# A change to a kernel

A Trainium2 kernel in Tile. Each change is traced through the code before it is run; then its result is given, and at the end why.

## The inputs

The reference program's inputs, by name, type and shape:

~~~text
x: float32 [16, 48, 48, 96]
L0_conv_in_proj_w: float32 [384, 96]
L0_conv_conv_w: float32 [3, 3, 1, 192]
L0_conv_conv_b: float32 [192]
L0_conv_x_proj_w: float32 [4, 38, 192]
L0_conv_dt_proj_w: float32 [4, 192, 6]
L0_conv_dt_proj_b: float32 [4, 192]
L0_conv_A_log: float32 [4, 192, 16]
L0_conv_Ds: float32 [4, 192]
L0_conv_out_proj_w: float32 [96, 192]
L0_conv_e1_w: float32 [384, 192]
L0_conv_e1_b: float32 [384]
L0_conv_bn1_g: float32 [384]
L0_conv_bn1_b: float32 [384]
L0_conv_bn1_m: float32 [384]
L0_conv_bn1_v: float32 [384]
L0_conv_e2_w: float32 [3, 3, 1, 384]
L0_conv_e2_b: float32 [384]
L0_conv_bn2_g: float32 [384]
L0_conv_bn2_b: float32 [384]
L0_conv_bn2_m: float32 [384]
L0_conv_bn2_v: float32 [384]
L0_conv_e3_w: float32 [96, 384]
L0_conv_e3_b: float32 [96]
L0_conv_se1_w: float32 [48, 96]
L0_conv_se1_b: float32 [48]
L0_conv_se2_w: float32 [96, 48]
L0_conv_se2_b: float32 [96]
L0_ffn_W1: float32 [384, 96]
L0_ffn_b1: float32 [384]
L0_ffn_W2: float32 [96, 384]
L0_ffn_b2: float32 [96]
L1_conv_in_proj_w: float32 [384, 96]
L1_conv_conv_w: float32 [192, 1, 3, 3]
L1_conv_conv_b: float32 [192]
L1_conv_x_proj_w: float32 [4, 38, 192]
L1_conv_dt_proj_w: float32 [4, 192, 6]
L1_conv_dt_proj_b: float32 [4, 192]
L1_conv_A_logs: float32 [768, 16]
L1_conv_Ds: float32 [768]
L1_conv_out_norm_g: float32 [192]
L1_conv_out_norm_b: float32 [192]
L1_conv_out_proj_w: float32 [96, 192]
L1_ffn_W1: float32 [384, 96]
L1_ffn_b1: float32 [384]
L1_ffn_W2: float32 [96, 384]
L1_ffn_b2: float32 [96]
~~~

## The kernel

This version passes the check below.

~~~python
import collections
import inspect
import itertools
from contextlib import ExitStack
import numpy as np
import concourse.bass as bass
import concourse.tile as tile
from concourse import mybir
from concourse._compat import with_exitstack
from concourse.masks import make_identity
F32 = mybir.dt.float32
F16 = mybir.dt.float16
F8 = mybir.dt.float8e5
AF = mybir.ActivationFunctionType
ALU = mybir.AluOpType
AX = mybir.AxisListType
NB = 16
HW = 48
L = HW * HW
DM = 96
DI = 192
NS = 16
DR = 6
NT = L // 128
HID = 384
PW = HW + 2
SUB = 384
CH = 2 * SUB
NCH = L // CH
ND = 32
NG = 4
GROUPS = NS // NG
STEPS = 2 * NCH * 12 * GROUPS
SPARE = 1.0
_P = np.arange(128)
KK = np.stack([np.zeros(128, int), (_P >= 64).astype(int), np.ones(128, int)])
DD = np.stack([_P, 128 + _P % 64, _P])
DB = 128 + _P % 64
class Pack:
    def __init__(self):
        self.at, self.n, self.parts = {}, 0, []
    def add(self, name, a):
        a = np.asarray(a)
        a = a.reshape(a.shape[0], -1)
        self.at[name] = (self.n, a.shape[1], a.shape[0])
        self.n += a.shape[1]
        self.parts.append(a)
    def array(self):
        out = np.zeros((128, self.n), np.float32)
        for (at, width, rows), a in zip(self.at.values(), self.parts):
            out[:rows, at : at + width] = a
        return out
def pack_scan(pk, t, in_proj_w, conv_w, conv_b, x_proj_w, dt_proj_w, dt_proj_b, a_log, ds, out_w):
    wt = in_proj_w.T
    pk.add(t + "wxa", wt[:, :128])
    pk.add(t + "wxb", wt[:, DB])
    pk.add(t + "wza", wt[:, DI : DI + 128])
    pk.add(t + "wzb", wt[:, DI + 128 :])
    pairs = np.zeros((128, 6), np.float32)
    pairs[:64, :3], pairs[64:, :3], pairs[:64, 3:] = conv_w[128:, 0::3], conv_w[128:, 1::3], conv_w[128:, 2::3]
    pk.add(t + "cw", np.concatenate([conv_w[:128], pairs], 1))
    pk.add(t + "cb", np.stack([conv_b[:128], conv_b[DB]], 1))
    wbc = np.zeros((128, 3, 4, NS, 2), np.float32)
    wdt = np.zeros((128, 3, 4, DR), np.float32)
    dtw = np.zeros((4, DR, 2, 3, 128), np.float32)
    vec = np.zeros((128, 2, 3), np.float32)
    dsv = np.zeros((128, 2, 3), np.float32)
    al = np.zeros((ND, NG, 2, 3, 4, GROUPS), np.float32)
    for pair in range(2):
        for j in range(3):
            k = 2 * pair + KK[j]
            rows = x_proj_w[k, :, DD[j]]
            for kk in range(2):
                on = KK[j] == kk
                wdt[on, j, 2 * pair + kk] = rows[on, :DR]
                wbc[on, j, 2 * pair + kk, :, 0] = rows[on, DR : DR + NS]
                wbc[on, j, 2 * pair + kk, :, 1] = rows[on, DR + NS :]
                dtw[2 * pair + kk, :, pair, j, on] = dt_proj_w[k, DD[j]][on]
            vec[:, pair, j] = dt_proj_b[k, DD[j]]
            dsv[:, pair, j] = ds[k, DD[j]]
            rates = a_log[k, DD[j]].reshape(4, ND, GROUPS, NG)
            al[:, :, pair, j] = rates.transpose(1, 3, 0, 2)
    pk.add(t + "wbc", wbc)
    pk.add(t + "wdt", wdt)
    pk.add(t + "dtw", dtw.reshape(4 * DR, -1))
    pk.add(t + "dtb", vec)
    pk.add(t + "ds", dsv)
    pk.add(t + "al", al.reshape(128, -1))
    pk.add(t + "owa", out_w.T[:128])
    pk.add(t + "owb", out_w.T[128:])
def cols(v, n=3):
    return np.asarray(v).reshape(n, 128).T
def folds():
    return np.repeat(np.eye(ND, dtype=np.float32), NG, 0)
def sub(ap):
    return ap.rearrange("p (q f) -> p q f", f=SUB)
def img(ap, w=HW):
    return ap.rearrange("p (h w) -> p h w", w=w)
def swapped(ap):
    return ap.rearrange("p (w h) -> p h w", h=HW)
NQ = L // SUB
PQ = SUB // HW
TQ = SUB // 128
class Net:
    def __init__(self, ctx, tc, wpack, at, b2, ffw):
        self.tc, self.nc = tc, tc.nc
        nc = self.nc
        pool = lambda name, **kw: ctx.enter_context(tc.tile_pool(name=name, **kw))
        self.const = pool("const", bufs=1)
        self.dram = pool("dram", bufs=1, space=bass.MemoryType.DRAM)
        self.small = pool("small", bufs=2)
        self.sw = pool("sw", bufs=2)
        self.ps = pool("ps", bufs=2, space=bass.MemoryType.PSUM)
        self.psy = pool("psy", bufs=1, space=bass.MemoryType.PSUM)
        self.big = pool("big", bufs=6)
        self.one = pool("one", bufs=1)
        self.work = pool("work", bufs=2)
        self.pq = pool("pq", bufs=2, space=bass.MemoryType.PSUM)
        self.w = self.const.tile([128, wpack.shape[1]], F32, name="wpack_sb")
        self.at = at
        half = wpack.shape[1] // 2
        nc.sync.dma_start(self.w[:, :half], wpack[:, :half])
        nc.scalar.dma_start(self.w[:, half:], wpack[:, half:])
        self.ident = self.const.tile([128, 128], F32, name="ident")
        make_identity(nc, self.ident)
        self.ones = self.const.tile([128, 1], F32, name="ones")
        nc.vector.memset(self.ones, 1.0)
        self.centre = self.const.tile([128, 4, DI], F32, name="centre")
        nc.vector.memset(self.centre, -1.0 / DI)
        nc.vector.memset(self.centre[64:, 1, :], 0.0)
        nc.vector.memset(self.centre[:64, 2, :], 0.0)
        for k, n, at in ((0, slice(0, 128), 0), (1, slice(0, 64), 128), (2, slice(64, 128), 128), (3, slice(0, 128), 0)):
            c = self.centre[n, k, at : at + n.stop - n.start]
            nc.vector.tensor_tensor(c, c, self.ident[n, n], ALU.add)
        self.ident16 = self.const.tile([128, 128], F16, name="ident16")
        nc.vector.tensor_copy(self.ident16, self.ident)
        self.ones16 = self.const.tile([128, 128], F16, name="ones16")
        nc.vector.memset(self.ones16, 0.0)
        nc.vector.memset(self.ones16[:1, :], 1.0)
        self.eps = {}
        for e in (1e-6, 1e-5):
            self.eps[e] = self.const.tile([128, 1], F32, name=f"eps{len(self.eps)}")
            nc.vector.memset(self.eps[e], e)
        self.a, self.skip = {}, {}
        for t in ("l0", "l1"):
            a = self.const.tile([128, 2 * 12 * GROUPS], F32, name=t + "_a")
            nc.scalar.activation(a, self.get(t + "al"), AF.Exp)
            nc.vector.tensor_scalar_mul(a, a, -1.0)
            self.a[t] = a
            d = self.small.tile([128, 3], F32, name="dsum")
            dv = self.get(t + "ds")
            nc.vector.tensor_tensor(d, dv[:, 0:3], dv[:, 3:6], ALU.add)
            self.skip[t] = self.const.tile([128, 3, 128], F32, name=t + "_skip")
            for j in range(3):
                nc.vector.tensor_scalar_mul(self.skip[t][:, j, :], self.ident, d[:, j : j + 1])
        self.bn = {}
        for t, bias in (("bn1", "e1b"), ("bn2", "e2b")):
            s = self.const.tile([128, 3], F32, name=t + "_s")
            nc.scalar.activation(s, self.get(t + "v"), AF.Sqrt, bias=self.eps[1e-5])
            nc.vector.reciprocal(s, s)
            nc.vector.tensor_tensor(s, s, self.get(t + "g"), ALU.mult)
            b = self.const.tile([128, 3], F32, name=t + "_b")
            nc.vector.tensor_tensor(b, self.get(bias), self.get(t + "m"), ALU.subtract)
            nc.vector.tensor_tensor(b, b, s, ALU.mult)
            nc.vector.tensor_tensor(b, b, self.get(t + "b"), ALU.add)
            self.bn[t] = (s, b)
        self.ow1 = {}
        for v, name in (("g", "ong"), ("b", "onb")):
            for i, half in enumerate("ab"):
                n = (128, 64)[i]
                o = self.const.tile([n, DM], F32, name=f"ow{half}{v}")
                nc.vector.tensor_scalar_mul(o, self.get("l1ow" + half), self.get(name)[:n, i : i + 1])
                self.ow1[v, half] = o
        self.ff = {}
        for i, t in enumerate(("l0", "l1")):
            st = self.bigt([128, HID + 3 * DM], "st")
            nc.sync.dma_start(st, ffw[:, i])
            w8 = self.const.tile([128, HID + 3 * DM], F8, name=t + "_w8")
            nc.vector.tensor_copy(w8, st, saturate=False)
            b8 = self.small.tile([128, 3], F8, name="b8")
            nc.vector.tensor_copy(b8, self.get(t + "b1"), saturate=False)
            b1 = self.const.tile([128, 3], F32, name=t + "_b1")
            nc.vector.tensor_copy(b1, b8)
            b2s = self.bigt([128, DM], "b2s")
            nc.scalar.dma_start(b2s, b2[i : i + 1, :].broadcast_to([128, DM]))
            b28 = self.bigt([128, DM], "b28", F8)
            nc.vector.tensor_copy(b28, b2s, saturate=False)
            b2q = self.const.tile([128, TQ * DM], F16, name=t + "_b2")
            for k in range(TQ):
                nc.vector.tensor_copy(b2q[:, k * DM : (k + 1) * DM], b28)
            self.ff[t] = (w8, b1, b2q)
        self.taps = {}
        twice = self.bigt([128, 128], "twice")
        for i in range(2):
            nc.vector.tensor_tensor(
                twice[:, 64 * i : 64 * i + 64], self.ident[:, :64], self.ident[:, 64:], ALU.add
            )
        for name, w, at, of, n in (
            ("l0a", "l0cw", 0, self.ident, 9),
            ("l0b", "l0cw", 9, twice, 6),
            ("l1a", "l1cw", 0, self.ident, 9),
            ("l1b", "l1cw", 9, twice, 6),
            ("e0", "e2w", 0, self.ident, 9),
            ("e1", "e2w", 9, self.ident, 9),
            ("e2", "e2w", 18, self.ident, 9),
        ):
            dg = self.one.tile([128, 9, 128], F32, name="dg")
            nc.vector.memset(dg, 0.0)
            for k in range(n):
                nc.vector.tensor_scalar_mul(dg[:, k, :], of, self.get(w)[:, at + k : at + k + 1])
            d = self.dram.tile([128, 9 * 128], F32, name="taps_" + name)
            nc.sync.dma_start(d, dg.rearrange("p k m -> p (k m)"))
            self.taps[name] = d
        self.load = {"gp": 0.0, "ve": 0.0}
        self.s = []
        for i in range(2):
            d = lambda name, shape: self.dram.tile(shape, F32, name=f"{name}_{i}")
            self.s.append(
                {
                    "x": d("x", [128, NT * DM]),
                    "xt": d("xt", [DM, L]),
                    "u": [d(f"u{j}", [128, L]) for j in range(3)],
                    "y": [d(f"y{j}", [128, L]) for j in range(3)],
                    "bc": d("bc", [4 * NS, NCH * 2 * CH]),
                    "dd": {(p, j): d(f"dd{p}{j}", [128, NCH * 2 * CH]) for p in range(2) for j in range(3)},
                }
            )
    def get(self, name):
        at, width, rows = self.at[name]
        return self.w[:rows, at : at + width]
    def bigt(self, shape, name, dt=F32):
        return self.big.tile(shape, dt, name=name, tag="big")
    def pst(self, name="pst"):
        return self.pq.tile([128, 512], F32, name=name, tag="pq")
    def piped(self, n, weight, *stages, by=2):
        vals = [None] * n
        n2 = n // by
        assert n2 * by == n
        for t in range(n2 + len(stages) - 1):
            for k in reversed(range(len(stages))):
                for q in range(by * (t - k), by * (t - k + 1)) if 0 <= t - k < n2 else ():
                    vals[q] = stages[k](q, vals[q])
            yield weight
    def columns(self, weight, put, *terms, by=2):
        nc = self.nc
        def product(q, _):
            o = self.pst()
            for k, (w, y) in enumerate(terms):
                y = y(q) if callable(y) else img(y[:, q * SUB : (q + 1) * SUB])
                nc.tensor.matmul(
                    img(o[: w.shape[1], :SUB]), lhsT=w, rhs=y, start=(k == 0), stop=(k == len(terms) - 1)
                )
            return o
        yield from self.piped(NQ, weight, product, put, by=by)
    def gp(self, us):
        self.load["gp"] += us
    def ve(self, us):
        self.load["ve"] += us
    def norm(self, x, eps):
        nc = self.nc
        m = self.small.tile([128, NT], F32, name="m")
        nc.vector.tensor_reduce(m, x, AX.X, ALU.add)
        nc.vector.tensor_scalar_mul(m, m, -1.0 / DM)
        self.ve(2.4)
        yield 1
        xm = self.bigt([128, NT, DM], "xm")
        for i in range(NT):
            nc.scalar.activation(xm[:, i, :], x[:, i, :], AF.Identity, bias=m[:, i : i + 1])
            if i % 3 == 2:
                yield 0.8
        sq = self.bigt([128, NT, DM], "sq")
        for i in range(2):
            at = slice(i * NT // 2, (i + 1) * NT // 2)
            nc.scalar.activation(sq[:, at], xm[:, at], AF.Square)
            yield 0.8
        s = self.small.tile([128, NT], F32, name="s")
        nc.vector.tensor_reduce(s, sq, AX.X, ALU.add)
        self.ve(2)
        yield 1
        nc.scalar.activation(s, s, AF.Sqrt, bias=self.eps[eps], scale=1.0 / DM)
        yield 1.5
        r = self.small.tile([128, NT], F32, name="r")
        nc.vector.reciprocal(r, s)
        yield 1
        for i in range(NT):
            nc.scalar.activation(xm[:, i, :], xm[:, i, :], AF.Identity, scale=r[:, i : i + 1])
            if i % 3 == 2:
                yield 0.8
        return xm
    def channels_first(self, xn, dt, name):
        nc = self.nc
        xt = self.bigt([DM, L], name, dt)
        def turned(q, _):
            p = self.pst()
            for i in range(TQ):
                nc.tensor.transpose(p[:DM, i * 128 : (i + 1) * 128], xn[:, TQ * q + i, :], self.ident)
            return p
        def put(q, p):
            out = xt[:, q * SUB : (q + 1) * SUB]
            if dt == F32:
                nc.scalar.copy(out, p[:DM, :SUB])
            else:
                nc.scalar.activation(out, p[:DM, :SUB], AF.Identity, saturate=False)
        yield from self.piped(NQ, 0.9, turned, put)
        return xt
    def padded(self, name):
        nc = self.nc
        p = self.bigt([128, PW * PW], name)
        nc.gpsimd.memset(p[:, : PW + 1], 0.0)
        sides = p[:, PW - 2 : PW - 2 + PW * (PW - 1)].rearrange("p (r w) -> p r w", w=PW)
        nc.gpsimd.memset(sides[:, :, 0:3], 0.0)
        nc.gpsimd.memset(p[:, PW * (PW - 1) :], 0.0)
        return p
    def inside(self, p, q, x=1):
        return img(p, PW)[:, 1 + PQ * q : 1 + PQ + PQ * q, x : x + HW]
    def diagonals(self, name):
        dg = self.one.tile([128, 9, 128], F32, name="dg")
        self.nc.sync.dma_start(dg.rearrange("p k m -> p (k m)"), self.taps[name])
        return dg
    def conv(self, p, dg, put, half=False):
        nc = self.nc
        if half:
            taps = [(k, 0, 128) for k in range(3)] + [(k, 2, 64) for k in range(3)]
        else:
            taps = [(*divmod(k, 3), 128) for k in range(9)]
        last = None
        for q in range(NQ):
            o = self.pst()
            for k, (i, j, n) in enumerate(taps):
                nc.tensor.matmul(
                    img(o[:, :SUB]),
                    lhsT=dg[:n, k, :],
                    rhs=img(p[:n], PW)[:, PQ * q + i : PQ * q + i + PQ, j : j + HW],
                    start=(k == 0),
                    stop=(k == len(taps) - 1),
                )
                if k == 2 and last is not None:
                    put(q - 1, last)
                if k % 3 == 2:
                    yield 0.95
            last = o
        yield 0.5
        put(NQ - 1, last)
        yield 0.8
    def before(self, t, s, x):
        nc = self.nc
        xn = yield from self.norm(x, 1e-6)
        xt = yield from self.channels_first(xn, F32, "xt")
        nc.sync.dma_start(s["xt"], xt)
        u = [None] * 3
        cb = self.get(t + "cb")
        for name, half in (("wxa", "a"), ("wxb", "b")):
            dg = self.diagonals(t + half)
            p = self.padded(name)
            def pixels(q, o):
                if half == "a":
                    nc.scalar.copy(self.inside(p, q), img(o[:, :SUB]))
                else:
                    nc.scalar.copy(self.inside(p[:64], q), img(o[:64, :SUB]))
                    nc.scalar.copy(self.inside(p[64:], q, 0), img(o[64:, :SUB]))
            yield from self.columns(0.9 if half == "a" else 1.2, pixels, (self.get(t + name), xt))
            if half == "a":
                u[0] = self.bigt([128, L], "u0")
                def put(q, o):
                    nc.scalar.activation(
                        u[0][:, q * SUB : (q + 1) * SUB], o[:, :SUB], AF.Identity, bias=cb[:, 0:1]
                    )
                yield from self.conv(p, dg, put)
                nc.scalar.activation(u[0], u[0], AF.Silu)
                yield 2
                nc.sync.dma_start(s["u"][0], u[0])
                u[2] = self.bigt([128, L], "u2")
                for i in range(3):
                    at = slice(i * HW // 3, (i + 1) * HW // 3)
                    nc.scalar.copy(swapped(u[2])[:, at], img(u[0])[:, at])
                    yield 1
                nc.sync.dma_start(s["u"][2], u[2])
            else:
                u[1] = self.bigt([128, L], "u1")
                def put(q, o):
                    nc.scalar.activation(
                        u[1][:64, q * SUB : (q + 1) * SUB], o[:64, :SUB], AF.Identity, bias=cb[:64, 1:2]
                    )
                    nc.scalar.activation(
                        swapped(u[1][64:])[:, PQ * q : PQ * q + PQ, :],
                        img(o[64:, :SUB]),
                        AF.Identity,
                        bias=cb[64:, 1:2],
                    )
                yield from self.conv(p, dg, put, True)
                nc.scalar.activation(u[1], u[1], AF.Silu)
                yield 2
                nc.sync.dma_start(s["u"][1], u[1])
        wbc = self.get(t + "wbc").rearrange("p (j m) -> p j m", j=3)
        wdt = self.get(t + "wdt").rearrange("p (j m) -> p j m", j=3)
        dts = self.bigt([4 * DR, L], "dts")
        def put(q, o):
            nc.scalar.copy(dts[:, q * SUB : (q + 1) * SUB], o[: 4 * DR, :SUB])
        yield from self.columns(1, put, *((wdt[:, j, :], u[j]) for j in range(3)), by=1)
        rows = {}
        def put(q, o):
            c, half = divmod(q, 2)
            if half == 0:
                rows[c] = self.work.tile([128, CH], F32, name="row", tag="w3")
            nc.scalar.copy(rows[c][:, half * SUB : (half + 1) * SUB], o[:, :SUB])
            if half == 1:
                to = s["bc"].rearrange("r (c w f) -> r c w f", c=NCH, w=2)[:, c]
                nc.sync.dma_start(to, rows[c])
        yield from self.columns(1, put, *((wbc[:, j, :], u[j]) for j in range(3)), by=1)
        dtw = self.get(t + "dtw").rearrange("p (a m) -> p a m", m=128)
        def inputs(pair, j, dl):
            to = s["dd"][pair, j].rearrange("p (c w f) -> p c w f", c=NCH, w=2)
            for c in range(NCH):
                du = self.work.tile([128, CH], F32, name="du", tag="w3")
                cs = slice(c * CH, (c + 1) * CH)
                nc.gpsimd.tensor_tensor(du, dl[:, cs], u[j][:, cs], ALU.mult)
                self.gp(1.82)
                if c == 0:
                    nc.sync.dma_start(to[:, :, 0, :], dl.rearrange("p (c f) -> p c f", c=NCH))
                nc.sync.dma_start(to[:, c, 1, :], du)
                yield
        beside = iter(())
        for pair in range(2):
            for j in range(3):
                col = 3 * pair + j
                dl = self.bigt([128, L], "dl")
                def put(q, o):
                    nc.scalar.activation(
                        dl[:, q * SUB : (q + 1) * SUB],
                        o[:, :SUB],
                        AF.Identity,
                        bias=self.get(t + "dtb")[:, col : col + 1],
                    )
                for w in self.columns(1, put, (dtw[:, col, :], dts)):
                    next(beside, None)
                    yield w
                nc.scalar.activation(dl, dl, AF.Softplus)
                yield 2
                beside = inputs(pair, j, dl)
        for _ in beside:
            yield 1.3
    def scans(self, phases):
        nc, tc = self.nc, self.tc
        steps = []
        for f, (t, s, _, _) in enumerate(phases):
            for pair in range(2):
                for c in range(NCH) if pair == 0 else reversed(range(NCH)):
                    for j in range(3):
                        for i in range(0, 4, 2):
                            for g in range(GROUPS):
                                steps += [(f, t, s, pair, c, j, i + k, g) for k in range(2)]
        rates = {t: a.rearrange("p (a b i g) -> p a b i g", a=2, b=3, i=4) for t, a in self.a.items()}
        todo = [work for _, _, work, _ in phases]
        total = [w for _, _, _, w in phases]
        given = [0.0] * len(phases)
        ds, bcs, firsts, cur, pys, hcs = {}, {}, {}, {}, {}, {}
        folds, done = collections.deque(), []
        kept = {"carry": None, "before": None, "here": True}
        def ready(f):
            assert f == 0 or todo[f - 1] is None, "what a scan reads is not written yet"
        def load_d(tile):
            f, t, s, pair, c, j, i, g = steps[tile // 2 * 2 * GROUPS + tile % 2]
            ready(f)
            d = self.sw.tile([128, 2, CH], F32, name="d", bufs=4)
            rows = s["dd"][pair, j][32 * i : 32 * i + 32, c * 2 * CH : (c + 1) * 2 * CH]
            nc.sync.dma_start(d.rearrange("p w f -> p (w f)"), rows.unsqueeze(1).broadcast_to([ND, NG, 2 * CH]))
            ds[tile] = d
        def load_bc(block, g):
            f, t, s, pair, c, j, i, _ = steps[block * 6 * GROUPS]
            ready(f)
            b = self.sw.tile([128, 2, CH], F32, name="bc", bufs=6)
            at = (2 * pair + KK[j][32 * i]) * NS + g * NG
            rows = s["bc"][at : at + NG, c * 2 * CH : (c + 1) * 2 * CH]
            nc.sync.dma_start(b.rearrange("p w f -> p (w f)"), rows.unsqueeze(0).broadcast_to([ND, NG, 2 * CH]))
            bcs[block, g] = b
        def load_first(group):
            f, t, s, pair, c, j, i, g = steps[group * 4 * GROUPS]
            ready(f)
            firsts[group] = self.sw.tile([128, CH], F32, name="first", bufs=1)
            nc.sync.dma_start(firsts[group], s["u" if pair == 0 else "y"][j][:, c * CH : (c + 1) * CH])
        def of(n):
            return ds[n // (2 * GROUPS) * 2 + n % 2], bcs[n // (6 * GROUPS), n // 2 % GROUPS]
        def decays(n):
            f, t, s, pair, c, j, i, g = steps[n]
            a = self.ps.tile([128, 2, 512], F32, name="a", tag="ps").rearrange("p q f -> p (q f)")[:, :CH]
            nc.scalar.activation(a, of(n)[0][:, 0, :], AF.Exp, scale=rates[t][:, pair, j, i, g : g + 1])
            cur["a", n] = a
        def added(n):
            d, bc = of(n)
            b = self.sw.tile([128, CH], F32, name="b", bufs=4)
            nc.gpsimd.tensor_tensor(b, d[:, 1, :], bc[:, 0, :], ALU.mult)
            cur["b", n] = b
        def folded(n, hcs):
            f, t, s, pair, c, j, i, g = steps[n]
            group = n // (4 * GROUPS)
            if (i, g) == (0, 0):
                py = self.psy.tile([128, 2, 512], F32, name="py")
                pys[group] = py
                first = firsts.pop(group)
                for q in range(2):
                    nc.tensor.matmul(
                        py[:, q, :SUB],
                        lhsT=self.skip[t][:, j, :] if pair == 0 else self.ident,
                        rhs=first[:, q * SUB : (q + 1) * SUB],
                        start=True,
                        stop=False,
                    )
                if (group + 1) * 4 * GROUPS % STEPS:
                    load_first(group + 1)
            py = pys[group]
            for q in range(2):
                for k in range(2):
                    nc.tensor.matmul(
                        py[32 * (i + k) : 32 * (i + k) + 32, q, :SUB],
                        lhsT=self.fold,
                        rhs=hcs[k][:, q * SUB : (q + 1) * SUB],
                        start=False,
                        stop=(g == GROUPS - 1),
                    )
            if (i, g) == (2, GROUPS - 1):
                done.append(group)
        def stored(group):
            f, t, s, pair, c, j, i, g = steps[group * 4 * GROUPS]
            yt = self.sw.tile([128, CH], F32, name="yt", bufs=1)
            nc.scalar.copy(sub(yt), pys.pop(group)[:, :, :SUB])
            nc.sync.dma_start(s["y"][j][:, c * CH : (c + 1) * CH], yt)
        def step(n):
            f, t, s, pair, c, j, i, g = steps[n]
            if (j, i, g) == (0, 0, 0):
                kept["before"] = kept["carry"] if c != (0, NCH - 1)[pair] else None
                kept["carry"] = self.sw.tile([128, 12 * GROUPS], F32, name="carry")
            way = (lambda ap: ap) if pair == 0 else (lambda ap: ap[:, ::-1])
            last = CH - 1 if pair == 0 else 0
            at = (4 * j + i) * GROUPS + g
            start = 0.0 if kept["before"] is None else kept["before"][:, at : at + 1]
            a, b, cc = cur.pop(("a", n)), cur.pop(("b", n)), of(n)[1][:, 1, :]
            load = self.load
            load["gp"] = max(load["gp"], load["ve"] - 4.0)
            here = load["gp"] + 2 * 1.82 > load["ve"] + 1.81 + SPARE
            load["gp"] += 1.82 if here else 2 * 1.82
            load["ve"] += 2.76 if here else 1.81
            h = a if here else self.sw.tile([128, CH], F32, name="h")
            nc.vector.tensor_tensor_scan(way(h), way(a), way(b), start, ALU.mult, ALU.add)
            hc = self.sw.tile([128, CH], F32, name="hc", bufs=6)
            def product():
                (nc.vector if here else nc.gpsimd).tensor_tensor(hc, h, cc, ALU.mult)
            if here:
                product()
                product = None
            if c != (NCH - 1, 0)[pair]:
                nc.scalar.copy(kept["carry"][:, at : at + 1], h[:, last : last + 1])
            hcs[n] = hc
            if n % 2:
                folds.append((n + (3 if not here else 1 if kept["here"] else 2), n - 1))
            kept["here"] = here
            return product
        blocks, tiles = len(steps) // (6 * GROUPS), len(steps) // GROUPS
        bc_at = collections.defaultdict(list)
        for block in range(blocks):
            for g, slot in enumerate((-16, -16, -6, -4)):
                at = block * 6 * GROUPS
                bc_at[at + (slot if at % STEPS else max(slot, -10))].append((block, g))
        for n in range(-4 * GROUPS - 2, len(steps) + 4):
            for block, g in bc_at.get(n, ()):
                load_bc(block, g)
            if (n + 8) % STEPS == 0 and n + 8 < len(steps):
                load_first((n + 8) // (4 * GROUPS))
            if (n + 2) % (2 * GROUPS) == 0:
                tile = (n + 2) // GROUPS + 2
                for k in range(tile, tile + 2):
                    if 0 <= k < tiles:
                        load_d(k)
            if 0 <= n < len(steps):
                f = n // STEPS
                share = (n % STEPS + 1 - START) / (END - START)
                here = 0
                while todo[f] is not None and (share >= 1 or given[f] < total[f] * share - (here > 0)):
                    w = next(todo[f], None)
                    if w is None:
                        todo[f] = None
                    else:
                        given[f] += w
                        here += w
            product = step(n) if 0 <= n < len(steps) else None
            if 0 <= n + 2 < len(steps):
                decays(n + 2)
            if 0 <= n + 3 < len(steps):
                added(n + 3)
            if product:
                product()
            while folds and folds[0][0] <= n:
                _, m = folds.popleft()
                folded(m, (hcs.pop(m), hcs.pop(m + 1)))
            if done:
                stored(done.pop())
    def loaded_y(self, s):
        y = []
        for j in range(3):
            y.append(self.bigt([128, L], f"y{j}"))
            self.nc.sync.dma_start(y[j], s["y"][j])
        same = lambda yj: lambda q: img(yj[:, q * SUB : (q + 1) * SUB])
        turned = lambda yj: lambda q: swapped(yj)[:, q * PQ : (q + 1) * PQ]
        return y, same(y[0]), same(y[1]), turned(y[1]), turned(y[2])
    def merge(self, s):
        nc = self.nc
        y, y0, y1, y1t, y2t = self.loaded_y(s)
        yield 2
        def put(q, o):
            nc.scalar.copy(y[0][:, q * SUB : (q + 1) * SUB], o[:, :SUB])
        yield from self.columns(1.2, put, (self.ident, y0), (self.ident, y2t))
        def put(q, o):
            nc.scalar.copy(y[1][:64, q * SUB : (q + 1) * SUB], o[:64, :SUB])
        yield from self.columns(1.2, put, (self.ident[:, :64], y1), (self.ident[:, 64:], y1t))
        return y[0], y[1][:64]
    def gate(self, t, s, ya, yb):
        nc = self.nc
        xt = self.bigt([DM, L], "xt")
        nc.sync.dma_start(xt, s["xt"])
        yield 1
        z = []
        for name, n in (("wza", 128), ("wzb", 64)):
            zi = self.bigt([n, L], name)
            z.append(zi)
            def put(q, o):
                nc.scalar.copy(zi[:, q * SUB : (q + 1) * SUB], o[:n, :SUB])
            yield from self.columns(0.9, put, (self.get(t + name), xt))
        for zi in z:
            nc.scalar.activation(zi, zi, AF.Silu)
        yield 3
        for c in range(NCH):
            for zi, y in zip(z, (ya, yb)):
                cs = slice(c * CH, (c + 1) * CH)
                nc.gpsimd.tensor_tensor(y[:, cs], y[:, cs], zi[:, cs], ALU.mult)
                self.gp(1.82)
                yield 1
        return z
    def branch(self, ya, yb):
        nc = self.nc
        s1, b1 = self.bn["bn1"]
        s2, b2 = self.bn["bn2"]
        t2 = self.bigt([DM, L], "t2")
        for m in range(3):
            dg = self.diagonals(f"e{m}")
            p = self.padded("e1")
            def pixels(q, o):
                nc.scalar.activation(
                    self.inside(p, q), img(o[:, :SUB]), AF.Relu, bias=b1[:, m : m + 1], scale=s1[:, m : m + 1]
                )
            ms = slice(m * 128, (m + 1) * 128)
            yield from self.columns(1.2, pixels, (self.get("e1a")[:, ms], ya), (self.get("e1c")[:, ms], yb))
            full = self.bigt([128, L], "tm")
            def put(q, o):
                nc.scalar.activation(
                    full[:, q * SUB : (q + 1) * SUB],
                    o[:, :SUB],
                    AF.Relu,
                    bias=b2[:, m : m + 1],
                    scale=s2[:, m : m + 1],
                )
            yield from self.conv(p, dg, put)
            def put(q, o):
                cs = slice(q * SUB, (q + 1) * SUB)
                if m == 0:
                    nc.scalar.activation(t2[:, cs], o[:DM, :SUB], AF.Identity, bias=self.get("e3b"))
                else:
                    nc.scalar.copy(t2[:, cs], o[:DM, :SUB])
            terms = [(self.get("e3w")[:, m * DM : (m + 1) * DM], full)]
            if m > 0:
                terms.append((self.ident[:DM, :DM], t2))
            yield from self.columns(0.9 if m == 0 else 1.2, put, *terms)
        mean = self.small.tile([DM, 1], F32, name="mean")
        nc.vector.tensor_reduce(mean, t2, AX.X, ALU.add)
        nc.vector.tensor_scalar_mul(mean, mean, 1.0 / L)
        self.ve(2.7)
        yield 1.5
        o = self.pst()
        nc.tensor.matmul(o[:48, :1], lhsT=self.get("se1w"), rhs=mean, start=True, stop=True)
        yield 1
        s48 = self.small.tile([48, 1], F32, name="s48")
        nc.scalar.activation(s48, o[:48, :1], AF.Relu, bias=self.get("se1b"))
        yield 1
        o = self.pst()
        nc.tensor.matmul(o[:DM, :1], lhsT=self.get("se2w"), rhs=s48, start=True, stop=True)
        yield 1
        s96 = self.small.tile([DM, 1], F32, name="s96")
        nc.scalar.activation(s96, o[:DM, :1], AF.Sigmoid, bias=self.get("se2b"))
        yield 1.5
        dg = self.small.tile([DM, DM], F32, name="dg96", bufs=1)
        nc.vector.tensor_scalar_mul(dg, self.ident[:DM, :DM], s96)
        yield 1
        return t2, dg
    def products(self, o, q, terms, start):
        for i in range(TQ):
            at = (TQ * q + i) * 128
            for k, (y, w) in enumerate(terms):
                self.nc.tensor.matmul(
                    o[:, i * DM : (i + 1) * DM],
                    lhsT=y[:, at : at + 128],
                    rhs=w,
                    start=start and k == 0,
                    stop=k == len(terms) - 1 and (start or i == TQ - 1),
                )
    def rows(self, x, q):
        return x[:, TQ * q : TQ * (q + 1), :].rearrange("p s c -> p (s c)")
    def add_out(self, x, terms, scaled=(), scale=None):
        nc = self.nc
        def first(q, _):
            o = self.pst()
            self.products(o, q, scaled, True)
            return o
        def times(q, o):
            y = self.work.tile([128, TQ * DM], F32, name="y2", tag="w3")
            for i in range(TQ):
                at, cs = TQ * q + i, slice(i * DM, (i + 1) * DM)
                nc.scalar.activation(y[:, cs], o[:, cs], AF.Identity, scale=scale[:, at : at + 1])
            return y
        def second(q, y):
            o = self.pst()
            for k, yk in enumerate([self.rows(x, q)] + ([] if y is None else [y])):
                nc.tensor.matmul(o[:, : TQ * DM], lhsT=self.ident, rhs=yk, start=k == 0, stop=False)
            self.products(o, q, terms, False)
            return o
        def put(q, o):
            nc.scalar.copy(self.rows(x, q), o[:, : TQ * DM])
        yield from self.piped(NQ, 1.2, *([first, times] if scaled else []), second, put, by=1)
    def centred(self, s):
        nc = self.nc
        y, *parts = self.loaded_y(s)
        sqa, sqb = (self.bigt([n, L], "sq") for n in (128, 64))
        yield 2
        def put(n, into, sq):
            def put(q, o):
                cs = slice(q * SUB, (q + 1) * SUB)
                nc.scalar.activation(sq[:, cs], o[:n, :SUB], AF.Square)
                nc.scalar.copy(into[:n, cs], o[:n, :SUB])
            return put
        halves = [
            self.columns(1.2, put(n, into, sq), *((self.centre[:, k, at : at + n], p) for k, p in enumerate(parts)), by=1)
            for n, into, sq, at in ((128, y[0], sqa, 0), (64, y[1], sqb, 128))
        ]
        for a, b in zip(*halves):
            yield a + b
        ya, yb = y[0], y[1][:64]
        o = self.pst()
        for i in range(NT):
            for k, sq in enumerate((sqa, sqb)):
                nc.tensor.matmul(
                    o[:, i : i + 1],
                    lhsT=sq[:, i * 128 : (i + 1) * 128],
                    rhs=self.ones[: sq.shape[0], :],
                    start=(k == 0),
                    stop=(k == 1),
                )
            if i % 3 == 2:
                yield 0.8
        yield 0.5
        r = self.small.tile([128, NT], F32, name="rt")
        nc.scalar.activation(r, o[:, :NT], AF.Sqrt, bias=self.eps[1e-5], scale=1.0 / DI)
        yield 1.5
        nc.vector.reciprocal(r, r)
        return ya, yb, r
    def feed_forward(self, t, x):
        nc = self.nc
        w8, b1, b2 = self.ff[t]
        xn = yield from self.norm(x, 1e-5)
        xq = yield from self.channels_first(xn, F8, "xq")
        hq = self.bigt([128, 3, L], "hq", F8)
        h1 = {}
        def hidden(n, _):
            q, m = divmod(n, 3)
            o = self.pst()
            nc.tensor.matmul(
                o[:, :SUB],
                lhsT=w8[:DM, m * 128 : (m + 1) * 128],
                rhs=xq[:, q * SUB : (q + 1) * SUB],
                start=True,
                stop=True,
            )
            return o
        def rounded(n, o):
            q, m = divmod(n, 3)
            if m == 0:
                h1[q] = self.work.tile([128, 3, SUB], F16, name="h1", tag="w3")
            nc.scalar.copy(h1[q][:, m, :], o[:, :SUB])
            nc.scalar.activation(h1[q][:, m, :], h1[q][:, m, :], AF.Relu, bias=b1[:, m : m + 1])
        def packed(n, _):
            q, m = divmod(n, 3)
            if m == 2:
                nc.vector.tensor_copy(hq[:, :, q * SUB : (q + 1) * SUB], h1[q], saturate=False)
                self.ve(1)
        yield from self.piped(3 * NQ, 0.8, hidden, rounded, packed, by=1)
        def product(q, _):
            o = self.pst()
            for i in range(TQ):
                at = (TQ * q + i) * 128
                for m in range(3):
                    nc.tensor.matmul(
                        o[:, i * DM : (i + 1) * DM],
                        lhsT=hq[:, m, at : at + 128],
                        rhs=w8[:, HID + m * DM : HID + (m + 1) * DM],
                        start=(m == 0),
                        stop=(m == 2),
                    )
            return o
        y1 = self.bigt([128, NT, DM], "y1", F16)
        def half(q, o):
            nc.scalar.copy(self.rows(y1, q), o[:, : TQ * DM])
        yield from self.piped(NQ, 1, product, half)
        def biased(q, _):
            o = self.pst()
            nc.tensor.matmul(o[:, : TQ * DM], lhsT=self.ident16, rhs=self.rows(y1, q), start=True, stop=False)
            nc.tensor.matmul(o[:, : TQ * DM], lhsT=self.ones16, rhs=b2, start=False, stop=True)
            return o
        yield from self.piped(NQ, 0.9, biased, half)
        def added(q, _):
            o = self.pst()
            nc.tensor.matmul(o[:, : TQ * DM], lhsT=self.ident, rhs=self.rows(x, q), start=True, stop=False)
            nc.tensor.matmul(o[:, : TQ * DM], lhsT=self.ident16, rhs=self.rows(y1, q), start=False, stop=True)
            return o
        def put(q, o):
            nc.scalar.copy(self.rows(x, q), o[:, : TQ * DM])
        yield from self.piped(NQ, 0.9, added, put)
    def tokens(self, src):
        x = self.bigt([128, NT, DM], "xs")
        self.nc.sync.dma_start(x, src)
        return x
    def first(self, i, src):
        x = self.tokens(src)
        yield 4
        yield from self.before("l0", self.s[i], x)
    def middle(self, i, src):
        nc, s = self.nc, self.s[i]
        ya, yb = yield from self.merge(s)
        yield from self.gate("l0", s, ya, yb)
        t2, dg = yield from self.branch(ya, yb)
        x = self.tokens(src)
        yield 4
        yield from self.add_out(x, [(ya, self.get("l0owa")), (yb, self.get("l0owb")), (t2, dg)])
        yield from self.feed_forward("l0", x)
        nc.sync.dma_start(s["x"], x.rearrange("p s c -> p (s c)"))
        yield from self.before("l1", s, x)
    def final(self, i, out):
        nc, s = self.nc, self.s[i]
        ya, yb, r = yield from self.centred(s)
        za, zb = yield from self.gate("l1", s, ya, yb)
        x = self.tokens(s["x"].rearrange("p (s c) -> p s c", c=DM))
        yield 4
        yield from self.add_out(
            x,
            [(za, self.ow1["b", "a"]), (zb, self.ow1["b", "b"])],
            [(ya, self.ow1["g", "a"]), (yb, self.ow1["g", "b"])],
            r,
        )
        yield from self.feed_forward("l1", x)
        nc.sync.dma_start(out, x)
WORK = {"first": 123.7, "middle": 297.2, "final": 104.1}
START, END = 4, 276
@with_exitstack
def metaformer_kernel(ctx: ExitStack, tc: tile.TileContext, x, wpack, at, b2, ffw, fold, out):
    nc = tc.nc
    net = Net(ctx, tc, wpack, at, b2, ffw)
    net.fold = net.const.tile([128, ND], F32, name="fold_sb")
    nc.scalar.dma_start(net.fold, fold)
    image = lambda ap, m: ap[m].rearrange("(s p) c -> p s c", p=128)
    first = lambda m: (net.first(m % 2, image(x, m)), WORK["first"])
    middle = lambda m: (net.middle(m % 2, image(x, m)), WORK["middle"])
    final = lambda m: (net.final(m % 2, image(out, m)), WORK["final"])
    phases = []
    def phase(t, m, *work):
        gens = [g for g, _ in work]
        phases.append((t, net.s[m % 2], itertools.chain(*gens), sum(w for _, w in work)))
    for m in range(0, NB, 2):
        phase("l0", m, *([final(m - 1)] if m else []), first(m + 1))
        phase("l0", m + 1, middle(m))
        phase("l1", m, middle(m + 1))
        phase("l1", m + 1, final(m), *([first(m + 2)] if m + 2 < NB else []))
    with tc.manual_schedule():
        for _ in first(0)[0]:
            pass
        net.scans(phases)
        for _ in final(NB - 1)[0]:
            pass
def packed(i):
    pk = Pack()
    for t, cw, al, ds in (
        ("l0", i["L0_conv_conv_w"].reshape(9, DI).T, "A_log", "Ds"),
        ("l1", i["L1_conv_conv_w"].reshape(DI, 9), "A_logs", "Ds"),
    ):
        g = lambda n: i[f"L{t[1]}_conv_{n}"]
        pack_scan(
            pk,
            t,
            g("in_proj_w"),
            cw,
            g("conv_b"),
            g("x_proj_w"),
            g("dt_proj_w"),
            g("dt_proj_b"),
            g(al).reshape(4, DI, NS),
            g(ds).reshape(4, DI),
            g("out_proj_w"),
        )
        pk.add(t + "b1", cols(i[f"L{t[1]}_ffn_b1"]))
    g = lambda n: i[f"L0_conv_{n}"]
    for t in ("bn1", "bn2"):
        for v in "gbmv":
            pk.add(t + v, cols(g(f"{t}_{v}")))
    pk.add("e1b", cols(g("e1_b")))
    pk.add("e2b", cols(g("e2_b")))
    pk.add("e1a", g("e1_w").T[:128])
    pk.add("e1c", g("e1_w").T[128:])
    pk.add("e2w", g("e2_w").reshape(9, 3, 128).transpose(2, 1, 0))
    pk.add("e3w", g("e3_w").T.reshape(3, 128, DM).transpose(1, 0, 2))
    pk.add("e3b", g("e3_b")[:, None])
    pk.add("se1w", g("se1_w").T)
    pk.add("se1b", g("se1_b")[:, None])
    pk.add("se2w", g("se2_w").T)
    pk.add("se2b", g("se2_b")[:, None])
    for n in ("g", "b"):
        v = i[f"L1_conv_out_norm_{n}"]
        pk.add("on" + n, np.stack([v[:128], np.concatenate([v[128:], np.zeros(64, np.float32)])], 1))
    ffw = np.zeros((128, 2, HID + 3 * DM), np.float32)
    for k in range(2):
        ffw[:DM, k, :HID] = i[f"L{k}_ffn_W1"].T
        ffw[:, k, HID:] = i[f"L{k}_ffn_W2"].T.reshape(3, 128, DM).transpose(1, 0, 2).reshape(128, 3 * DM)
    b2 = np.stack([i["L0_ffn_b2"], i["L1_ffn_b2"]])
    return pk, ffw, b2
def kernel(**inputs):
    import concourse.bacc as bacc
    from concourse.bass_utils import run_bass_kernel_spmd
    i = {k: np.asarray(v) for k, v in inputs.items()}
    pk, ffw, b2 = packed(i)
    x = np.ascontiguousarray(i["x"]).reshape(NB, L, DM)
    arrays = {
        "in_x_dram": x,
        "in_wpack_dram": pk.array(),
        "in_b2_dram": b2,
        "in_ffw_dram": ffw,
        "in_fold_dram": folds(),
    }
    nc = bacc.Bacc("TRN2", target_bir_lowering=False, num_devices=1)
    ap = {
        n: nc.dram_tensor(n, a.shape, mybir.dt.from_np(a.dtype), kind="ExternalInput").ap()
        for n, a in arrays.items()
    }
    out = nc.dram_tensor("out_0_dram", (NB, L, DM), F32, kind="ExternalOutput").ap()
    with tile.TileContext(nc) as tc:
        metaformer_kernel(
            tc,
            ap["in_x_dram"],
            ap["in_wpack_dram"],
            pk.at,
            ap["in_b2_dram"],
            ap["in_ffw_dram"],
            ap["in_fold_dram"],
            out,
        )
    r = run_bass_kernel_spmd(nc, [arrays], core_ids=[0])
    return r.results[0]["out_0_dram"].reshape(NB, HW, HW, DM)
~~~

## The check

Each version is built for the chip and then run in the instruction-level simulator with its race detector on. The run must end, and the outputs must be finite and agree with the reference within bounds. A version can fail by a data race, a semaphore race, a deadlock, NaN or inf, wrong values, a read of memory that it has not written, or a refusal by the build. The simulator fills memory that was never written with NaN and refuses most reads of bytes that still belong to an earlier tile. Tile gives a tile its slot at its first write; tiles of one tag take their slots in the order in which the code first writes them, while other ready work may be reordered; a deadlock over slots is found when the kernel is built.

## Change 1, to the kernel above

~~~diff
--- before.py
+++ after.py
@@ -315,7 +315,7 @@
         return img(p, PW)[:, 1 + PQ * q : 1 + PQ + PQ * q, x : x + HW]
     def diagonals(self, name):
         dg = self.one.tile([128, 9, 128], F32, name="dg")
-        self.nc.sync.dma_start(dg.rearrange("p k m -> p (k m)"), self.taps[name])
+        self.nc.scalar.dma_start(dg.rearrange("p k m -> p (k m)"), self.taps[name])
         return dg
     def conv(self, p, dg, put, half=False):
         nc = self.nc
@@ -334,14 +334,14 @@
                     start=(k == 0),
                     stop=(k == len(taps) - 1),
                 )
-                if k == 2 and last is not None:
+                if k == 5 and last is not None:
                     put(q - 1, last)
                 if k % 3 == 2:
-                    yield 0.95
+                    yield 1
             last = o
-        yield 0.5
+        yield 1
         put(NQ - 1, last)
-        yield 0.8
+        yield 0.6
     def before(self, t, s, x):
         nc = self.nc
         xn = yield from self.norm(x, 1e-6)
@@ -578,9 +578,12 @@
                     w = next(todo[f], None)
                     if w is None:
                         todo[f] = None
+                        print("phase", f, "given", given[f], "of", total[f], "at", n % STEPS)
                     else:
                         given[f] += w
                         here += w
+            if done:
+                stored(done.pop())
             product = step(n) if 0 <= n < len(steps) else None
             if 0 <= n + 2 < len(steps):
                 decays(n + 2)
@@ -588,35 +591,32 @@
                 added(n + 3)
             if product:
                 product()
-            while folds and folds[0][0] <= n:
+            while folds and folds[0][0] <= n and not (done and folds[0][1] % (4 * GROUPS) == 0):
                 _, m = folds.popleft()
                 folded(m, (hcs.pop(m), hcs.pop(m + 1)))
-            if done:
-                stored(done.pop())
     def loaded_y(self, s):
         y = []
         for j in range(3):
             y.append(self.bigt([128, L], f"y{j}"))
-            self.nc.sync.dma_start(y[j], s["y"][j])
+            self.nc.scalar.dma_start(y[j], s["y"][j])
         same = lambda yj: lambda q: img(yj[:, q * SUB : (q + 1) * SUB])
         turned = lambda yj: lambda q: swapped(yj)[:, q * PQ : (q + 1) * PQ]
-        return y, same(y[0]), same(y[1]), turned(y[1]), turned(y[2])
+        xt = self.bigt([DM, L], "xt")
+        self.nc.scalar.dma_start(xt, s["xt"])
+        return xt, y, same(y[0]), same(y[1]), turned(y[1]), turned(y[2])
     def merge(self, s):
         nc = self.nc
-        y, y0, y1, y1t, y2t = self.loaded_y(s)
+        xt, y, y0, y1, y1t, y2t = self.loaded_y(s)
         yield 2
         def put(q, o):
             nc.scalar.copy(y[0][:, q * SUB : (q + 1) * SUB], o[:, :SUB])
-        yield from self.columns(1.2, put, (self.ident, y0), (self.ident, y2t))
+        yield from self.columns(0.85, put, (self.ident, y0), (self.ident, y2t), by=1)
         def put(q, o):
             nc.scalar.copy(y[1][:64, q * SUB : (q + 1) * SUB], o[:64, :SUB])
-        yield from self.columns(1.2, put, (self.ident[:, :64], y1), (self.ident[:, 64:], y1t))
-        return y[0], y[1][:64]
-    def gate(self, t, s, ya, yb):
-        nc = self.nc
-        xt = self.bigt([DM, L], "xt")
-        nc.sync.dma_start(xt, s["xt"])
-        yield 1
+        yield from self.columns(0.85, put, (self.ident[:, :64], y1), (self.ident[:, 64:], y1t), by=1)
+        return xt, y[0], y[1][:64]
+    def gate(self, t, xt, ya, yb):
+        nc = self.nc
         z = []
         for name, n in (("wza", 128), ("wzb", 64)):
             zi = self.bigt([n, L], name)
@@ -632,9 +632,9 @@
                 cs = slice(c * CH, (c + 1) * CH)
                 nc.gpsimd.tensor_tensor(y[:, cs], y[:, cs], zi[:, cs], ALU.mult)
                 self.gp(1.82)
-                yield 1
+                yield 0.8
         return z
-    def branch(self, ya, yb):
+    def branch(self, ya, yb, src):
         nc = self.nc
         s1, b1 = self.bn["bn1"]
         s2, b2 = self.bn["bn2"]
@@ -647,7 +647,7 @@
                     self.inside(p, q), img(o[:, :SUB]), AF.Relu, bias=b1[:, m : m + 1], scale=s1[:, m : m + 1]
                 )
             ms = slice(m * 128, (m + 1) * 128)
-            yield from self.columns(1.2, pixels, (self.get("e1a")[:, ms], ya), (self.get("e1c")[:, ms], yb))
+            yield from self.columns(1.4, pixels, (self.get("e1a")[:, ms], ya), (self.get("e1c")[:, ms], yb))
             full = self.bigt([128, L], "tm")
             def put(q, o):
                 nc.scalar.activation(
@@ -667,7 +667,9 @@
             terms = [(self.get("e3w")[:, m * DM : (m + 1) * DM], full)]
             if m > 0:
                 terms.append((self.ident[:DM, :DM], t2))
-            yield from self.columns(0.9 if m == 0 else 1.2, put, *terms)
+            yield from self.columns(0.9 if m == 0 else 1.4, put, *terms)
+            if m == 1:
+                x = self.tokens(src)
         mean = self.small.tile([DM, 1], F32, name="mean")
         nc.vector.tensor_reduce(mean, t2, AX.X, ALU.add)
         nc.vector.tensor_scalar_mul(mean, mean, 1.0 / L)
@@ -688,7 +690,7 @@
         dg = self.small.tile([DM, DM], F32, name="dg96", bufs=1)
         nc.vector.tensor_scalar_mul(dg, self.ident[:DM, :DM], s96)
         yield 1
-        return t2, dg
+        return t2, dg, x
     def products(self, o, q, terms, start):
         for i in range(TQ):
             at = (TQ * q + i) * 128
@@ -722,10 +724,10 @@
             return o
         def put(q, o):
             nc.scalar.copy(self.rows(x, q), o[:, : TQ * DM])
-        yield from self.piped(NQ, 1.2, *([first, times] if scaled else []), second, put, by=1)
+        yield from self.piped(NQ, 1.7 if scaled else 1.2, *([first, times] if scaled else []), second, put, by=1)
     def centred(self, s):
         nc = self.nc
-        y, *parts = self.loaded_y(s)
+        xt, y, *parts = self.loaded_y(s)
         sqa, sqb = (self.bigt([n, L], "sq") for n in (128, 64))
         yield 2
         def put(n, into, sq):
@@ -735,11 +737,11 @@
                 nc.scalar.copy(into[:n, cs], o[:n, :SUB])
             return put
         halves = [
-            self.columns(1.2, put(n, into, sq), *((self.centre[:, k, at : at + n], p) for k, p in enumerate(parts)), by=1)
+            self.columns(1.7, put(n, into, sq), *((self.centre[:, k, at : at + n], p) for k, p in enumerate(parts)), by=1)
             for n, into, sq, at in ((128, y[0], sqa, 0), (64, y[1], sqb, 128))
         ]
-        for a, b in zip(*halves):
-            yield a + b
+        for weights in zip(*halves):
+            yield from weights
         ya, yb = y[0], y[1][:64]
         o = self.pst()
         for i in range(NT):
@@ -758,7 +760,7 @@
         nc.scalar.activation(r, o[:, :NT], AF.Sqrt, bias=self.eps[1e-5], scale=1.0 / DI)
         yield 1.5
         nc.vector.reciprocal(r, r)
-        return ya, yb, r
+        return xt, ya, yb, r
     def feed_forward(self, t, x):
         nc = self.nc
         w8, b1, b2 = self.ff[t]
@@ -822,29 +824,26 @@
         yield from self.piped(NQ, 0.9, added, put)
     def tokens(self, src):
         x = self.bigt([128, NT, DM], "xs")
-        self.nc.sync.dma_start(x, src)
+        self.nc.scalar.dma_start(x, src)
         return x
     def first(self, i, src):
         x = self.tokens(src)
-        yield 4
+        yield 3
         yield from self.before("l0", self.s[i], x)
     def middle(self, i, src):
         nc, s = self.nc, self.s[i]
-        ya, yb = yield from self.merge(s)
-        yield from self.gate("l0", s, ya, yb)
-        t2, dg = yield from self.branch(ya, yb)
-        x = self.tokens(src)
-        yield 4
+        xt, ya, yb = yield from self.merge(s)
+        yield from self.gate("l0", xt, ya, yb)
+        t2, dg, x = yield from self.branch(ya, yb, src)
         yield from self.add_out(x, [(ya, self.get("l0owa")), (yb, self.get("l0owb")), (t2, dg)])
         yield from self.feed_forward("l0", x)
         nc.sync.dma_start(s["x"], x.rearrange("p s c -> p (s c)"))
         yield from self.before("l1", s, x)
     def final(self, i, out):
         nc, s = self.nc, self.s[i]
-        ya, yb, r = yield from self.centred(s)
-        za, zb = yield from self.gate("l1", s, ya, yb)
+        xt, ya, yb, r = yield from self.centred(s)
         x = self.tokens(s["x"].rearrange("p (s c) -> p s c", c=DM))
-        yield 4
+        za, zb = yield from self.gate("l1", xt, ya, yb)
         yield from self.add_out(
             x,
             [(za, self.ow1["b", "a"]), (zb, self.ow1["b", "b"])],
~~~

### Trace

1. Hunks in order.
- `diagonals`: the load of `dg` (pool `one`, one slot) moves from the sync queue to the scalar queue.
- `conv`: `put(q - 1, last)` moves from k == 2 to k == 5, and weights change; this touches the `pq` banks.
- `scans`: adds a print, moves `stored` from the end of an iteration to before `step`, and guards the fold loop; this touches `py` (pool `psy`, one slot), `yt` and `hc`.
- `loaded_y`: loads go to the scalar queue, and `xt` (tag `big`) is now loaded here.
- `merge`: unpacks six values and uses by=1. `gate` takes `xt`.
- `branch`: takes `src` and loads `x` after m == 1.
- `add_out`: weight only.
- `centred`: carries `xt`, and weights are yielded one by one.
- `tokens`, `first`, `middle`, `final`: scalar queue, new argument lists, and `x` loaded before `gate` in `final`.

2. Names and arities. `loaded_y` returns `xt, y, same, same, turned, turned`, which is six values. `merge` unpacks six, and `centred` uses `xt, y, *parts`, leaving four parts for four `centre` planes. `merge` returns three and `middle` takes three. `centred` returns `xt, ya, yb, r` and `final` takes four. `gate(self, t, xt, ya, yb)` is called as `gate("l0", xt, ya, yb)` and as `"l1"`, and its body no longer uses `s`. `branch` returns `t2, dg, x`, with `x` set when m is 1 of 0..2. All names resolve.

3. `conv` with k == 5. Does the half case reach it? Its taps are 3 + 3 = 6, so k runs 0..5 and k == 5 is the last tap. At q=0 `last` is None. At q=1 `o` is the second `pq` tile, and `put(0)` comes at k == 5. At q=2 the new `o` needs the slot of q=0, whose last reader was that put, earlier in code. At q=5 put(4) happens, then put(5) after the loop. Never more than two banks are live, which is `bufs=2`.

4. `merge` with by=1. Each trip of `piped` runs put(t-1) and then product(t). In the first pass product(q) reads `y0` columns of q before put(q) overwrites them. In the second, `y1t` reads `y1` across all columns, while earlier puts wrote `y[1][:64, ...]`. Does that corrupt the sum? `self.ident[:, 64:]` has zeros on rows 0..63, so those rows contribute zero times a finite value, and rows 64.. are never written. The smaller `by` leaves that unchanged.

5. `centred`. Does `yield from weights` work on a tuple? It yields two floats, and `w` is added to `given` each time. Both generators have advanced by then. PSUM: half a puts t-1 and allocates t while b's t-1 is live, giving two tiles; then b does the same. `y[0]` columns t-1 are written by a after b's product t-1 of the previous trip. The order holds.

6. The fold guard. GROUPS = 4, so a group has 16 steps, and folds carry m even; the first of a group has m % 16 == 0. Group 0's last fold is m=14 from n=15, due at 16, 17 or 18. Group 1's first is m=16 from n=17, due from 18. If both fall at 18, `folded(14)` fills `done`, the loop stops at m=16, and iteration 19 calls `stored(0)` before the fold. So `pys.pop(0)` and its scalar copy precede the next group's first write of `py`. One slot suffices.

7. Does the delay overrun `hc` (6 slots)? With m=16 folded at iteration 19, hc 16..19 are live, four tiles. The undisturbed latest case, due m+4, has five. It closes.

8. The end of the loop. The last step N-1 is due at N+2 at latest. `done` is filled there, and `stored` now runs at N+3. `range(..., len(steps) + 4)` ends with N+3, so the last store is issued, with no iteration spare.

9. The phase boundary. The last group of phase f-1 is folded at relative step 2 at latest, and `stored` runs at relative 3. When does the work of phase f first read `s["y"]`? `share` is (n % STEPS + 1 - 4)/272; at relative 3 it is 0, and `given < 0` is false. At relative 4 it is 1/272 and work starts. The write to `s["y"]` therefore still precedes `loaded_y` in code, and Tile tracks the DRAM tile.

10. `load_first` for the second direction. Group 9 (pair 1, c=2, j=0) is loaded inside group 8's first fold and reads `y[0]` chunk 2, stored by group 6. Group 8's first fold follows `stored(7)`. Group 11 is loaded in group 10's first fold and needs group 8, already stored. The order stands.

11. Changed weights. Could `ready` assert? STEPS = 2·3·12·4 = 288. Work is drained when share >= 1, at relative 275, whatever `given` is. The next phase's loads begin at 278 (`max(slot, -10)`, and tile 72 at n=278) and 280. `todo[f-1]` is None by then. The print touches no instruction.

12. `big`, six slots, in `middle`. y0, y1, y2, xt make four. y2 ends after the first columns. In `gate`, y0, y1, xt, wza, wzb make five; xt and both z then end. In `branch` m=0: ya, yb, p, tm, t2, five. After m=1's columns p and tm are finished: ya, yb, t2, x, four. In m=2 p and tm are added, exactly six. In `add_out` four remain. `feed_forward` starts after ya, yb, t2 have ended.

13. `big` in `final`. y0, y1, y2, xt, sqa, sqb make six. `x` is written after the statistic matmuls, when y2, sqa and sqb have their last readers behind them: y0, y1, xt, x, then wza, wzb, six again. Each tile past a full pool waits only on accesses earlier in code, so no cycle forms.

14. Moved reads. `xt` is written by `before` of the same image to `s["xt"]`, in an earlier phase; the next write is in `before("l1")`, after the load. `s["x"]` is written in `middle` and not between the old and new place in `final`. The input image is never written.

15. Scalar queue DMAs. Is the queue legal for them? The Trainium skill's DMA page allows plain copies from ACT, and refuses only casts and accumulates there; all these are F32 to F32. The same page warns that queue order is not completion order; Tile's semaphores cover taps, `y`, `xt` and `x` through their tile accesses. A DMA waiting on the scalar queue stalls later activations, but the releasers of `dg` and `big` are earlier in code, with matmuls fed by earlier activations. No wait points forward.

16. Weighing. No fault was met. The riskiest new access is the first write of `py` for a group after the deferred `stored`, closed by `not (done and folds[0][1] % (4 * GROUPS) == 0)`; next is the full six-slot count, closed by the last readers preceding `tokens`. The forecast is a pass.

Verdict before the run: it passes the check (chance of passing: 90 in 100).

### Result

The version passed the check.

## Why change 1 passed

A near version deadlocked:

~~~text
DeadlockException: Deadlock detected!
Tile py_139767 (needed by I-139768, InstMatmult from kernel.py::501) is waiting for a slot of tag 'py' (without tag= or offset=, a tile's tag is its name) of pool 'psy' (bufs=1); all of that tag's slots are held by py_139577.
Tile first_139770 (needed by I-139771, InstDMACopy from kernel.py::480) is waiting for a slot of tag 'first' (without tag= or offset=, a tile's tag is its name) of pool 'sw' (bufs=1); all of that tag's slots are held by first_139580.
If the tiles on a line above must be live at the same time, raise bufs= for their tag or give some of them another tag.
  line 946, in kernel: with tile.TileContext(nc) as tc:
~~~

From that version to this one:

~~~diff
--- before.py
+++ after.py
@@ -592,5 +592,5 @@
             if product:
                 product()
-            while folds and folds[0][0] <= n:
+            while folds and folds[0][0] <= n and not (done and folds[0][1] % (4 * GROUPS) == 0):
                 _, m = folds.popleft()
                 folded(m, (hcs.pop(m), hcs.pop(m + 1)))
~~~

The weak place is a group border. A pair is due 3 steps after its odd step when that step is not `here`, but 1 step after when both its steps are. So if step 15 is not `here` and steps 16 and 17 are, m=14 and m=16 both fall due at iteration 18; the printed load increments allow that pattern.

The near version lacks only the guard. It then folds both at 18, so the next group's first matmul on `py` is issued before `stored`, which now runs in iteration 19. The message fits: the matmul waits for the one `py` slot, and `load_first`'s DMA waits for the one `first` slot, which that matmul must read. The guard stops at `folds[0][1] % (4 * GROUPS) == 0` while `done` is full, so `stored` is issued first.

The old kernel had the same unguarded loop, but `stored(done.pop())` stood directly behind it. Likely that sufficed because its scalar copy needs only earlier matmuls. After the move, phase work from `next(todo[f], None)` comes between; its scalar instructions likely wait for matmuls queued behind the blocked one. The message does not name that link.

The rule is inferred from code and message: with `bufs=1` and the engines' order fixed by `tc.manual_schedule()`, the releasing read must not wait on work queued behind the next tile's first write.

On a chip. No chip run of this version is shown, and a pass in the simulator leaves that open.

The trace in hindsight. The forecast was right. Step 6 decided it: it found the collision at 18 and the guard that defers m=16 to 19, behind `stored`. The due times, five `hc` tiles, relative steps 3, 4, 275, 278 and 280, and the six `big` tiles recount correctly.

Step 6 did not ask how the old, unguarded loop would survive that collision, so it missed that moving `stored` behind the phase work likely makes the guard necessary. Step 15's "No wait points forward" was argued only for `dg` and `big`; the pass settles it for this build. Step 14 names the next write of `s["xt"]` only for `middle`; for `final` it is `before("l0")` of the next image on that buffer, which also stands after the load.

To carry over. When the read that frees a one-slot PSUM tile is moved to a later iteration, check whether two groups' folds can fall due together, and what is issued between the next group's first write and that read.
